# A change to a kernel

A Trainium2 kernel in raw Bass. Each change is traced through the code before it is run; then its result is given, and at the end why.

## The inputs

From the reference program:

~~~python
kernel_name = 'mk_gnn_resnorm_d2_gnn_r8_7e9587'
~~~

The reference program's inputs, by name, type and shape:

~~~text
x: float32 [12500, 96]
src: int32 [212500]
dst: int32 [212500]
edge_attr_96: float32 [212500, 96]
L0_gnn_W: float32 [96, 96]
L0_gnn_b: float32 [96]
L1_gnn_Wq: float32 [96, 96]
L1_gnn_bq: float32 [96]
L1_gnn_Wk: float32 [96, 96]
L1_gnn_bk: float32 [96]
L1_gnn_We: float32 [96, 96]
L1_gnn_be: float32 [96]
L1_gnn_Wv: float32 [96, 96]
L1_gnn_bv: float32 [96]
~~~

## The kernel

This version passes the check below. Parts that the changes do not touch are left out, as marked.

~~~python
from contextlib import ExitStack
import concourse.bass as bass
from concourse import mybir
from concourse.alu_op_type import AluOpType as ALU
FP32 = mybir.dt.float32
I32 = mybir.dt.int32
U16 = mybir.dt.uint16
BF16 = mybir.dt.bfloat16
ACT = mybir.ActivationFunctionType
AX = mybir.AxisListType
DVE_ENGINE = mybir.EngineType.DVE
PE_ENGINE = mybir.EngineType.PE
SP_ENGINE = mybir.EngineType.SP
P = 128
NODES, EDGES, D, HEADS = 12500, 212500, 96, 8
HD = D // HEADS
NT = -(-NODES // P)
ET = -(-EDGES // P)
LAST_ROWS = NODES - (NT - 1) * P
G = 4
RING = 4
BODY = G * RING
TURNS = -(-(ET + NT - 1) // BODY)
SCOLS = -(-((TURNS + 1) * BODY) // P)
STEPS = SCOLS * P
W0 = 2 * D
W1 = D + HEADS
C = 7
CHUNKS = NT // C
BLOCKS = 7
BT = NT // BLOCKS
TINY = 1e-37
EPS_MSG, EPS_LN, EPS_Z, CLIP = 1e-7, 1e-5, 1e-6, 5.0
def build(nc, x, ids, dst_last, edge_t, w0, wqkv, we, out):
    ctx = ExitStack()
    with ctx:
        def sb(name, shape, dt=FP32):
            return ctx.enter_context(nc.sbuf_tensor(name, shape, dt))
        def ps(name, shape, dt=FP32):
            return ctx.enter_context(nc.psum_tensor(name, shape, dt))
        def sem(name):
            return ctx.enter_context(nc.semaphore(name))
        table0 = nc.dram_tensor("table0", (NT * P, W0), FP32, kind="Internal").ap()
        table1 = nc.dram_tensor("table1", (NT * P, 2 * D), FP32, kind="Internal").ap()
        steps_dram = nc.dram_tensor("steps_dram", (4, STEPS), I32, kind="Internal").ap()
        xs = sb("xs", [P, NT, D])
        sums = sb("sums", [P, NT * W0])
        qs = sb("qs", [P, NT * D])
        rows = sb("rows", [P, RING, G, W0])
        onehot = sb("onehot", [P, RING, G, P])
# ... lines 51 to 56 left out
        ident = sb("ident", [P, P])
        w0_sb = sb("w0_sb", [D + 1, D])
        wqkv_sb = sb("wqkv_sb", [D + 1, 3 * D])
        we_sb = sb("we_sb", [D + 1, D])
        xt = sb("xt", [D + 1, 2, C * P])
        ys = sb("ys", [P, 2, C, D])
        bn = sb("bn", [P, C, 6])
        mv = sb("mv", [P, C, 2])
        std = sb("std", [P, C])
        scale = sb("scale", [P, 2, C, 2])
        zr = sb("zr", [P, 2, C, HEADS])
        xmax = sb("xmax", [P, BLOCKS])
        gmax = sb("gmax", [P, 3])
# ... lines 70 to 98 left out
        ea = carve(sums, [RING, G, P], parts=D + 1)
# ... lines 100 to 102 left out
        assert used[0] <= NT * W0
        sums0 = sums[:, :].rearrange("p (k c) -> p k c", c=W0)
        sums1 = sums[:, 0:NT * W1].rearrange("p (k c) -> p k c", c=W1)
        kv_ring = rows[:, :, :, :].rearrange("p a b c -> p (a b c)")[:, 0:2 * C * 2 * D].rearrange(
            "p (a k c) -> p a k c", a=2, c=2 * D)
        feat = onehot[:, :, :, :].rearrange("p a b c -> p (a b c)")[:, 0:2 * C * D].rearrange(
            "p (a k c) -> p a k c", a=2, c=D)
        banks = ps("banks", [P, 8, 512])
        flat = banks[:, :, :].rearrange("p a b -> p (a b)")
        ps_sum0 = [banks[:, 2 * b:2 * b + 2, :].rearrange("p a (c d) -> p a c d", d=256) for b in range(2)]
        ps_tr = flat[0:D, 0:C * P]
        ps_qn = banks[:, 0:2, :]
        ps_h = banks[:, 2:4, :]
        ps_kv = banks[:, 4:8, :]
        ps_e = [banks[:, b, 0:G * D] for b in range(2)]
        ps_q = [banks[:, 2 + b, 0:G * D] for b in range(2)]
        ps_t = banks[:, 4, :].rearrange("p (a b) -> p a b", b=P)
# ... lines 120 to 122 left out
        s_x = [sem(f"s_xin{b}") for b in range(BLOCKS)]
        s_w = sem("s_w")
        s_iota = sem("s_iota")
        s_dve = sem("s_dve")
        s_step = sem("s_step")
        s_ids = sem("s_ids")
        s_tin = sem("s_tin")
# ... lines 130 to 133 left out
        s_gm = sem("s_gm")
        s_gall = sem("s_gall")
        s_gneg = sem("s_gneg")
        s_m = sem("s_m")
        s_exp0 = sem("s_exp0")
        s_t0 = sem("s_t0")
        s_t0w = [sem(f"s_t0w{b}") for b in range(BLOCKS)]
# ... lines 141 to 145 left out
        s_fch = sem("s_fch")
        s_feat = sem("s_feat")
        s_ftr = sem("s_ftr")
        s_ft = sem("s_ft")
# ... lines 150 to 157 left out
        s_x1 = sem("s_x1")
        s_xcp = sem("s_xcp")
        s_ytr = sem("s_ytr")
        s_yt = sem("s_yt")
        s_qkv = sem("s_qkv")
        s_qcp = sem("s_qcp")
        s_kvcp = sem("s_kvcp")
        s_kvw = [sem(f"s_kvw{r}") for r in range(2)]
        s_zero = sem("s_zero")
        s_ones = sem("s_ones")
# ... lines 168 to 170 left out
        s_hot1 = sem("s_hot1")
# ... lines 172 to 182 left out
        s_out1 = sem("s_out1")
        s_y1 = sem("s_y1")
# ... lines 185 to 190 left out
        s_y2 = sem("s_y2")
        s_out = [sem(f"s_stored{b}") for b in range(2)]
        nodes = "(k p) c -> p k c"
        why = "the step table is clamped to the tiles when it is made"
        def step_values(engine, row, at, top):
            return nc.values_load_multi_w_load_instructions(
                step_tab[row:row + 1, bass.ds(at, G)], engines=[engine], min_val=0, max_val=top,
                skip_runtime_bounds_check_because=why)[1]
        def chunk_loop(engine, part):
            part(0, 0, 0, True, 0)
            part(1, 1, 0, True, 1)
            with engine.Fori(0, (CHUNKS - 2) // 2) as i:
                for b in range(2):
                    part(i * 2 + (2 + b), b, i + 1, True, 2)
            part(CHUNKS, 0, CHUNKS // 2, False, 2)
            part(CHUNKS + 1, 1, CHUNKS // 2, False, 3)
        block = ctx.enter_context(nc.Block())
        @block.sync
        def _(sp):
            sp.dma_start(last_i, dst_last.to_broadcast([P, ET])).then_inc(s_last, 16)
            for b in range(BLOCKS):
                sp.dma_start(xs[:, b * BT:(b + 1) * BT, :],
                             x[b * BT * P:(b + 1) * BT * P].rearrange(nodes, p=P)).then_inc(s_x[b], 16)
            sp.dma_start(w0_sb[:, :], w0).then_inc(s_w, 16)
            sp.dma_start(wqkv_sb[:, :], wqkv).then_inc(s_w, 16)
            sp.dma_start(we_sb[:, :], we).then_inc(s_w, 16)
            for b in range(BLOCKS):
                sp.wait_ge(s_t0, b + 1)
                sp.dma_start(table0[b * BT * P:(b + 1) * BT * P].rearrange(nodes, p=P),
                             sums0[:, b * BT:(b + 1) * BT]).then_inc(s_t0w[b], 16)
            sp.wait_ge(s_pack, 1)
            sp.dma_start(steps_dram.rearrange("q (j s) -> (q j) s", s=P), pack_i).then_inc(s_tab, 16)
            sp.wait_ge(s_tab, 16)
            sp.dma_start(step_tab[:, :], steps_dram).then_inc(s_tab, 16)
            with sp.Fori(0, CHUNKS // 2) as i:
                for b in range(2):
                    sp.wait_ge(s_kvcp, i * 2 + (b + 1))
                    sp.dma_start(table1[bass.ds(i * (2 * C * P) + b * C * P, C * P)].rearrange(nodes, p=P),
                                 kv_ring[:, b]).then_inc(s_kvw[b], 16)
            def load_edges(at, r):
                for u, tile in enumerate(step_values(SP_ENGINE, 3, at, ET - 1)):
                    sp.dma_start(ea[0:D, r, u, :],
                                 edge_t[bass.ds(tile, 1)].rearrange("a c e -> (a c) e")).then_inc(s_ea[r], 16)
            sp.wait_ge(s_ones, 1)
            for r in range(RING):
                load_edges(r * G, r)
            with sp.Fori(0, TURNS) as i:
                for r in range(RING):
                    sp.wait_ge(s_eu, i * RING + (r + 1))
                    load_edges(i * BODY + (BODY + r * G), r)
            for r in range(RING):
                sp.wait_ge(s_ea[r], 16 * G * (TURNS + 1))
            with sp.Fori(0, CHUNKS // 2 - 1) as i:
                for b in range(2):
                    sp.wait_ge(s_y2, i * 2 + (b + 1))
                    sp.dma_start(out[bass.ds(i * (2 * C * P) + b * C * P, C * P)].rearrange(nodes, p=P),
                                 ys[:, b]).then_inc(s_out[b], 16)
            at = (CHUNKS - 2) * C * P
            sp.wait_ge(s_y2, CHUNKS - 1)
            sp.dma_start(out[at:at + C * P].rearrange(nodes, p=P), ys[:, 0]).then_inc(s_out[0], 16)
            sp.wait_ge(s_y2, CHUNKS)
            sp.dma_start(out[at + C * P:(NT - 1) * P].rearrange(nodes, p=P), ys[:, 1, 0:C - 1]).then_inc(s_out[1], 16)
            sp.dma_start(out[(NT - 1) * P:NODES], ys[0:LAST_ROWS, 1, C - 1]).then_inc(s_out[1], 16)
            sp.wait_ge(s_out[0], 16 * CHUNKS // 2)
            sp.wait_ge(s_out[1], 16 * (CHUNKS // 2 + 1))
        @block.gpsimd
        def _(pool):
# ... lines 258 to 264 left out
            pool.wait_ge(s_iota, 5)
            pool.affine_select(out=ident[:, :], in_=ident[:, :], compare_op=ALU.is_equal, fill=0.0,
                               base=0, pattern=[[-1, P]], channel_multiplier=1).then_inc(s_iota, 1)
            def messages(b):
                pool.wait_ge(s_x[b], 16)
                pool.tensor_scalar(sums0[:, b * BT:(b + 1) * BT, D:W0], xs[:, b * BT:(b + 1) * BT], 0.0, EPS_MSG,
                                   ALU.max, ALU.add).then_inc(s_m, 1)
            for b in range(BLOCKS):
                messages(b)
            pool.wait_ge(s_gm, 1)
            pool.partition_all_reduce(gmax[:, 1:2], gmax[:, 0:1], P, bass.bass_isa.ReduceOp.max).then_inc(s_gall, 1)
            pool.wait_ge(s_step, 1)
            for j in range(SCOLS):
# ... lines 278 to 287 left out
                        pool.indirect_dma_start(out=rows[:, r, u, :], out_offset=None, in_=table0,
                                                in_offset=bass.IndirectOffsetOnAxis(ap=idx[:, r, u:u + 1], axis=0)
                                                ).then_inc(s_rows[r], 16)
            def keep(c, b):
                pool.wait_ge(s_x1, c + 1)
                pool.nop(nofuse=True)
                pool.tensor_copy(xs[:, bass.ds(c * C, C), :], ys[:, b]).then_inc(s_xcp, 1)
            with pool.Fori(0, CHUNKS // 2 - 1) as i:
                for b in range(2):
                    keep(i * 2 + b, b)
            pool.wait_ge(s_feat, CHUNKS)
            pool.memset(sums[:, 0:NT * W1], 0.0).then_inc(s_zero, 1)
            pool.wait_ge(s_zero, 1)
            pool.memset(ea[D:D + 1, :, :, :], 1.0).then_inc(s_ones, 1)
            pool.wait_ge(s_ones, 1)
            for b in range(2):
                pool.wait_ge(s_x1, CHUNKS - 1 + b)
                pool.tensor_copy(xs[:, (CHUNKS - 2 + b) * C:(CHUNKS - 1 + b) * C, :], ys[:, b]).then_inc(s_xcp, 1)
            for b in range(2):
                pool.wait_ge(s_kvw[b], 16 * (CHUNKS // 2))
            with pool.Fori(0, TURNS) as i:
                for r in range(RING):
# ... lines 310 to 312 left out
                        pool.indirect_dma_start(out=rows[:, r, u, :], out_offset=None, in_=table1,
                                                in_offset=bass.IndirectOffsetOnAxis(ap=idx[:, r, u:u + 1], axis=0)
                                                ).then_inc(s_rows1[r], 16)
            with pool.Fori(0, CHUNKS // 2) as i:
                for b in range(2):
                    pool.wait_ge(s_out1, i * 2 + (b + 1))
                    pool.nop(nofuse=True)
                    pool.tensor_tensor(ys[:, b], ys[:, b], xs[:, bass.ds(i * (2 * C) + b * C, C), :],
                                       ALU.add).then_inc(s_y1, 1)
        @block.tensor
        def _(pe):
            pe.wait_ge(s_iota, 6)
            for c in range(2 * SCOLS // 4 + 1):
                if c < 2 * SCOLS // 4:
# ... lines 327 to 343 left out
                        last = nc.tensor.matmul(ps_sum0[r % 2][:, u // 2, u % 2, 0:W0], onehot[:, r, u, :],
                                                rows[:, r, u, :], start=True, stop=True)
                    last.then_inc(s_sum, 1)
            def products(c, b, half, enters, behind):
                if enters:
                    pe.wait_ge(s_feat, c + 1)
                    if behind >= 2:
                        pe.wait_ge(s_qcp, c - 1)
                    for u in range(C):
                        last = nc.tensor.transpose(ps_tr[:, u * P:(u + 1) * P], feat[:, b, u, :], ident[:, :])
                    last.then_inc(s_ftr, 1)
                    pe.wait_ge(s_ft, c + 1)
                    if behind >= 1:
                        pe.wait_ge(s_y, c)
                    for u in range(C):
                        last = nc.tensor.matmul(ps_h[:, u // 4, (u % 4) * D:(u % 4 + 1) * D],
                                                xt[:, 0, u * P:(u + 1) * P], w0_sb[:, :], start=True, stop=True)
                    last.then_inc(s_h, 1)
                if behind in (1, 2):
                    pe.wait_ge(s_x1, c)
                    if not enters:
                        pe.wait_ge(s_qcp, c - 1)
                    for u in range(C):
                        last = nc.tensor.transpose(ps_tr[:, u * P:(u + 1) * P], ys[:, 1 - b, u, :], ident[:, :])
                    last.then_inc(s_ytr, 1)
                    pe.wait_ge(s_yt, c)
                    if behind >= 2:
                        pe.wait_ge(s_kvcp, c - 1)
                    for u in range(C):
                        node = xt[:, 1, u * P:(u + 1) * P]
                        nc.tensor.matmul(ps_qn[:, u // 4, (u % 4) * D:(u % 4 + 1) * D], node, wqkv_sb[:, 0:D],
                                         start=True, stop=True)
                        last = nc.tensor.matmul(ps_kv[:, u // 2, (u % 2) * 2 * D:(u % 2 + 1) * 2 * D], node,
                                                wqkv_sb[:, D:3 * D], start=True, stop=True)
                    last.then_inc(s_qkv, 1)
            pe.wait_ge(s_w, 48)
            chunk_loop(pe, products)
            def scores_ahead(at, r, n, turn):
                pe.wait_ge(s_hot1, n)
                for u in range(G):
                    last = nc.tensor.transpose(ps_t[:, u, :], onehot[:, r, u, :], ident[:, :])
                last.then_inc(s_tr, 1)
                pe.wait_ge(s_ea[r], turn)
                for u in range(G):
                    last = nc.tensor.matmul(ps_e[r % 2][:, u * D:(u + 1) * D], ea[:, r, u, :], we_sb[:, :],
                                            start=True, stop=True)
                last.then_inc(s_eu, 1)
                offs = step_values(PE_ENGINE, 2, at, (NT - 1) * D)
                pe.wait_ge(s_trc, n)
                for u in range(G):
                    last = nc.tensor.matmul(ps_q[r % 2][:, u * D:(u + 1) * D], onehot_t[:, r % 2, u, :],
                                            qs[:, bass.ds(offs[u], D)], start=True, stop=True)
                last.then_inc(s_qe, 1)
            def sum_values(r, n):
                pe.wait_ge(s_vals, n)
                for u in range(G):
                    last = nc.tensor.matmul(ps_sum1[r % 2][:, u, :], onehot[:, r, u, :], vals[:, r % 2, u, :],
                                            start=True, stop=True)
                last.then_inc(s_sum1, 1)
            pe.wait_ge(s_tab, 32)
            pe.wait_ge(s_ones, 1)
            pe.wait_ge(s_kvcp, CHUNKS)
            pe.wait_ge(s_qcp, CHUNKS)
            scores_ahead(0, 0, 1, 16 * G)
            for r in range(RING):
# ... lines 409 to 416 left out
            sum_values(RING - 1, TURNS * RING)
        @block.scalar
        def _(act):
            act.wait_ge(s_gneg, 1)
            for b in range(BLOCKS):
                act.wait_ge(s_m, b + 1)
                nc.scalar.activation(sums0[:, b * BT:(b + 1) * BT, 0:D], sums0[:, b * BT:(b + 1) * BT, D:W0],
                                     ACT.Exp, bias=gmax[:, 2:3]).then_inc(s_exp0, 1)
            def chunk(c, b, half, enters, behind):
                if behind in (1, 2):
                    act.wait_ge(s_var, c)
                    nc.scalar.activation(std[:, :], mv[:, :, 1], ACT.Sqrt).then_inc(s_std, 1)
                if enters:
                    act.wait_ge(s_ftr, c + 1)
                    nc.scalar.copy(xt[0:D, 0, :], ps_tr).then_inc(s_ft, 1)
                if behind in (1, 2):
                    act.wait_ge(s_scale, c)
                    for u in range(C):
                        y = ys[:, 1 - b, u, :]
                        last = nc.scalar.activation(y, y, ACT.Identity, bias=scale[:, 1 - b, u, 1:2],
                                                    scale=scale[:, 1 - b, u, 0:1])
                    last.then_inc(s_x1, 1)
                    act.wait_ge(s_ytr, c)
                    nc.scalar.copy(xt[0:D, 1, :], ps_tr).then_inc(s_yt, 1)
                    act.wait_ge(s_qkv, c)
                    kv = kv_ring[:, 1 - b]
                    if behind == 2:
                        act.wait_ge(s_kvw[b], half * 16)
                    nc.scalar.copy(kv[:, 0:6, :].rearrange("p (a k) c -> p a (k c)", a=3), ps_kv[:, 0:3, 0:4 * D])
                    nc.scalar.copy(kv[:, 6, :], ps_kv[:, 3, 0:2 * D]).then_inc(s_kvcp, 1)
            chunk_loop(act, chunk)
            def copy_onehot(b, n):
                act.wait_ge(s_tr, n)
                nc.scalar.copy(onehot_t[:, b, :, :], ps_t[:, :, :]).then_inc(s_trc, 1)
            copy_onehot(0, 1)
            with act.Fori(0, TURNS) as i:
                for r in range(RING):
                    copy_onehot((r + 1) % 2, i * RING + (r + 2))
                    act.wait_ge(s_clip, i * RING + (r + 1))
                    nc.scalar.activation(vals[:, r % 2, :, D:W1], score[:, :, :], ACT.Exp).then_inc(s_exp1, 1)
            def norm(c, b):
                act.wait_ge(s_var1, c + 1)
                nc.scalar.activation(std[:, :], mv[:, :, 1], ACT.Sqrt).then_inc(s_std1, 1)
                act.wait_ge(s_scale1, c + 1)
                for u in range(C):
                    y = ys[:, b, u, :]
                    last = nc.scalar.activation(y, y, ACT.Identity, bias=scale[:, b, u, 1:2], scale=scale[:, b, u, 0:1])
                last.then_inc(s_y2, 1)
            with act.Fori(0, CHUNKS // 2) as i:
                for b in range(2):
                    norm(i * 2 + b, b)
        @block.vector
        def _(dve):
            chain = [0]
            def link(ins):
                chain[0] += 1
                ins.then_inc(s_dve, 1)
                dve.wait_ge(s_dve, chain[0])
            V = nc.vector
# ... lines 476 to 484 left out
            def count_ended(j):
                link(V.tensor_scalar(hit, end_step, stepf[:, j:j + 1], None, ALU.is_lt, ALU.add,
                                     accum_out=cnt[:, j:j + 1]))
# ... lines 488 to 497 left out
            for j in range(7, 10):
                count_ended(j)
            dve.wait_ge(s_gall, 1)
            link(V.tensor_scalar(gmax[:, 1:2], gmax[:, 1:2], 0.0, EPS_MSG, ALU.max, ALU.add))
            V.tensor_scalar(gmax[:, 2:3], gmax[:, 1:2], -1.0, None, ALU.mult).then_inc(s_gneg, 1)
            for j in range(10, SCOLS):
                count_ended(j)
            link(V.tensor_tensor(kf, stepf, cnt, ALU.subtract))
# ... lines 506 to 514 left out
            for b in range(BLOCKS):
                dve.wait_ge(s_exp0, b + 1)
                t = sums0[:, b * BT:(b + 1) * BT]
                V.tensor_tensor(t[:, :, D:W0], t[:, :, D:W0], t[:, :, 0:D], ALU.mult).then_inc(s_t0, 1)
            dve.wait_ge(s_ids, 16 * SCOLS)
            for j in range(SCOLS):
                last = V.tensor_scalar(rel_s[:, j, :], ids_g[:, j, P:2 * P], kf[:, j:j + 1], None, ALU.subtract)
# ... lines 522 to 530 left out
                last.then_inc(s_tcp, 1)
            dve.wait_ge(s_tps, 2 * SCOLS // 4 + 1)
            V.tensor_copy(pack_i, ps_misc[0:4 * SCOLS, 0:P]).then_inc(s_pack, 1)
            def fill_slot(at, r, s):
                V.tensor_copy(idx[:, r, :], src_t[:, bass.ds(at, G)] if not isinstance(at, int) else src_t[:, at:at + G]
                              ).then_inc(s, 1)
            def make_onehot(at, r, u, n, s):
                rel = rel_t[:, bass.ds(at, n)] if not isinstance(at, int) else rel_t[:, at:at + n]
                ins = V.tensor_tensor(onehot[:, r, u:u + n, :], iota_n[:, :].unsqueeze(1).to_broadcast([P, n, P]),
                                      rel.unsqueeze(2).to_broadcast([P, n, P]), ALU.is_equal)
                if s is not None:
                    ins.then_inc(s, 1)
# ... lines 543 to 562 left out
            def statistics(b, c, s_in, s_bn, s_ag, s_var):
                def stats():
                    dve.wait_ge(s_in, c)
                    for u in range(C):
                        last = V.bn_stats(bn[:, u, :], ys[:, b, u, :])
                    last.then_inc(s_bn, 1)
                def aggregate():
                    dve.wait_ge(s_bn, c)
                    dve.nop(nofuse=True)
                    for u in range(C):
                        last = V.bn_aggr(mv[:, u, :], bn[:, u, :])
                    last.then_inc(s_ag, 1)
                def variance():
                    dve.wait_ge(s_ag, c)
                    V.tensor_scalar(mv[:, :, 1], mv[:, :, 1], EPS_LN, None, ALU.add).then_inc(s_var, 1)
                return stats, aggregate, variance
            def scales(b, c, s_std, s_rec, s_scale):
                dve.wait_ge(s_std, c)
                V.reciprocal(scale[:, b, :, 0], std[:, :]).then_inc(s_rec, 1)
                dve.wait_ge(s_rec, c)
                V.scalar_tensor_tensor(out=scale[:, b, :, 1], in0=mv[:, :, 0], scalar=-1.0, in1=scale[:, b, :, 0],
                                       op0=ALU.mult, op1=ALU.mult).then_inc(s_scale, 1)
            def nothing():
                pass
            def chunk(c, b, half, enters, behind):
                if behind >= 2:
                    dve.wait_ge(s_qkv, c - 1)
                    at = (c - 2) * (C * D)
                    q = ((lambda lo, n: qs[:, at + lo:at + lo + n]) if isinstance(c, int) else
                         (lambda lo, n: qs[:, bass.ds(at + lo, n)]))
                    V.tensor_scalar(q(0, 4 * D), ps_qn[:, 0, 0:4 * D], float(HD) ** -0.5, None, ALU.mult)
                    V.tensor_scalar(q(4 * D, 3 * D), ps_qn[:, 1, 0:3 * D], float(HD) ** -0.5, None,
                                    ALU.mult).then_inc(s_qcp, 1)
                stats = aggregate = variance = nothing
                if behind in (1, 2):
                    dve.wait_ge(s_h, c)
                    if behind == 2:
                        dve.wait_ge(s_xcp, c - 1)
                    at = c - 1
                    for lo, hi in ((0, 4), (4, C)):
                        last = V.tensor_tensor(ys[:, 1 - b, lo:hi, :], tiles(xs, at * C + lo, hi - lo),
                                               ps_h[:, lo // 4, 0:(hi - lo) * D].rearrange("p (a b) -> p a b", b=D),
                                               ALU.add)
                    last.then_inc(s_y, 1)
                    stats, aggregate, variance = statistics(1 - b, c, s_y, s_bn, s_ag, s_var)
                f = feat[:, b]
                if enters:
                    n = c * 3
                    t = tiles(sums0, c * C, C)
                    V.tensor_scalar(f, t[:, :, 0:D], TINY, None, ALU.max).then_inc(s_fch, 1)
                stats()
                if enters:
                    dve.wait_ge(s_fch, n + 1)
                    V.reciprocal(f, f).then_inc(s_fch, 1)
                aggregate()
                if enters:
                    dve.wait_ge(s_fch, n + 2)
                    V.tensor_tensor(f, f, t[:, :, D:W0], ALU.mult).then_inc(s_fch, 1)
                variance()
                if enters:
                    dve.wait_ge(s_fch, n + 3)
                    V.tensor_tensor(f, f, tiles(xs, c * C, C), ALU.add).then_inc(s_feat, 1)
                if behind in (1, 2):
                    scales(1 - b, c, s_std, s_rec, s_scale)
            def tiles(t, k, n):
                return t[:, k:k + n, :] if isinstance(k, int) else t[:, bass.ds(k, n), :]
            chunk_loop(dve, chunk)
            V.memset(zr[:, :, :, :], 0.0).then_inc(s_add1, 1)
            dve.wait_ge(s_zero, 1)
            def add_sums(at, r, n, done):
                offs = step_values(DVE_ENGINE, 1, at, (NT - 1) * W1)
                def add(u):
                    if u == 0:
                        dve.wait_ge(s_sum1, n)
                    dve.wait_ge(s_add1, done + (u + 1))
                    acc = sums[:, bass.ds(offs[u], W1)]
                    V.tensor_tensor(acc, acc, ps_sum1[r % 2][:, u, :], ALU.add).then_inc(s_add1, 1)
                return add
# ... lines 641 to 677 left out
            for u in range(G):
                add(u)
            dve.wait_ge(s_add1, TURNS * BODY + 1)
            def end_chunk(c, b, half, enters, behind):
                stats = aggregate = variance = nothing
                if behind in (1, 2):
                    stats, aggregate, variance = statistics(1 - b, c, s_y1, s_bn1, s_ag1, s_var1)
                if enters:
                    t = tiles(sums1, c * C, C)
                    n = c * 2
                    V.tensor_scalar(zr[:, b], t[:, :, D:W1], EPS_Z, None, ALU.add).then_inc(s_zch, 1)
                stats()
                if enters:
                    dve.wait_ge(s_zch, n + 1)
                    V.reciprocal(zr[:, b], zr[:, b]).then_inc(s_zch, 1)
                aggregate()
                if enters:
                    dve.wait_ge(s_zch, n + 2)
                    if behind == 2:
                        dve.wait_ge(s_out[b], half * 16)
                    V.tensor_tensor(ys[:, b].rearrange("p k (h d) -> p k h d", d=HD),
                                    t[:, :, 0:D].rearrange("p k (h d) -> p k h d", d=HD),
                                    zr[:, b].unsqueeze(3).to_broadcast([P, C, HEADS, HD]), ALU.mult).then_inc(s_out1, 1)
                variance()
                if behind in (1, 2):
                    scales(1 - b, c, s_std1, s_rec1, s_scale1)
            chunk_loop(dve, end_chunk)
def kernel(x, src, dst, edge_attr_96, L0_gnn_W, L0_gnn_b, L1_gnn_Wq, L1_gnn_bq, L1_gnn_Wk, L1_gnn_bk,
# ... lines 706 to 727 left out
    aps = [nc.dram_tensor(k, v.shape, mybir.dt.from_np(v.dtype), kind="ExternalInput").ap()
           for k, v in arrays.items()]
    out = nc.dram_tensor("out", (NODES, D), FP32, kind="ExternalOutput").ap()
# ... lines 731 to 733 left out
~~~

## The check

Each version is built for the chip and then run in the instruction-level simulator with its race detector on. The run must end, and the outputs must be finite and agree with the reference within bounds. A version can fail by a data race, a semaphore race, a deadlock, NaN or inf, wrong values, a read of memory that it has not written, or a refusal by the build. The simulator fills memory that was never written with NaN and refuses most reads of bytes that still belong to an earlier tile.

## Change 1, to the kernel above

~~~diff
--- before.py
+++ after.py
@@ -60,6 +60,7 @@
         we_sb = sb("we_sb", [D + 1, D])
         xt = sb("xt", [D + 1, 2, C * P])
         ys = sb("ys", [P, 2, C, D])
+        feat1 = sb("feat1", [P, C * D])
         bn = sb("bn", [P, C, 6])
         mv = sb("mv", [P, C, 2])
         std = sb("std", [P, C])
@@ -103,17 +104,19 @@
         assert used[0] <= NT * W0
         sums0 = sums[:, :].rearrange("p (k c) -> p k c", c=W0)
         sums1 = sums[:, 0:NT * W1].rearrange("p (k c) -> p k c", c=W1)
-        kv_ring = rows[:, :, :, :].rearrange("p a b c -> p (a b c)")[:, 0:2 * C * 2 * D].rearrange(
-            "p (a k c) -> p a k c", a=2, c=2 * D)
-        feat = onehot[:, :, :, :].rearrange("p a b c -> p (a b c)")[:, 0:2 * C * D].rearrange(
-            "p (a k c) -> p a k c", a=2, c=D)
+        rows_flat = rows[:, :, :, :].rearrange("p a b c -> p (a b c)")
+        onehot_flat = onehot[:, :, :, :].rearrange("p a b c -> p (a b c)")
+        qkv = [t[:, 0:C * 3 * D].rearrange("p (k c) -> p k c", c=3 * D) for t in (rows_flat, onehot_flat)]
+        feat = [t.rearrange("p (k c) -> p k c", c=D)
+                for t in (rows_flat[:, C * 3 * D:C * 4 * D], feat1[:, :])]
+        quot, done = ([rows_flat[:, (2 * a + b) * C * D:(2 * a + b + 1) * C * D].rearrange("p (k c) -> p k c", c=D)
+                       for b in range(2)] for a in range(2))
         banks = ps("banks", [P, 8, 512])
         flat = banks[:, :, :].rearrange("p a b -> p (a b)")
         ps_sum0 = [banks[:, 2 * b:2 * b + 2, :].rearrange("p a (c d) -> p a c d", d=256) for b in range(2)]
         ps_tr = flat[0:D, 0:C * P]
-        ps_qn = banks[:, 0:2, :]
         ps_h = banks[:, 2:4, :]
-        ps_kv = banks[:, 4:8, :]
+        ps_qkv = [banks[:, 4 + u % 4, 0:3 * D] for u in range(C)]
         ps_e = [banks[:, b, 0:G * D] for b in range(2)]
         ps_q = [banks[:, 2 + b, 0:G * D] for b in range(2)]
         ps_t = banks[:, 4, :].rearrange("p (a b) -> p a b", b=P)
@@ -123,6 +126,7 @@
         s_x = [sem(f"s_xin{b}") for b in range(BLOCKS)]
         s_w = sem("s_w")
         s_iota = sem("s_iota")
+        s_wq = sem("s_wq")
         s_dve = sem("s_dve")
         s_step = sem("s_step")
         s_ids = sem("s_ids")
@@ -134,7 +138,7 @@
         s_gm = sem("s_gm")
         s_gall = sem("s_gall")
         s_gneg = sem("s_gneg")
-        s_m = sem("s_m")
+        s_relu = sem("s_relu")
         s_exp0 = sem("s_exp0")
         s_t0 = sem("s_t0")
         s_t0w = [sem(f"s_t0w{b}") for b in range(BLOCKS)]
@@ -161,7 +165,7 @@
         s_yt = sem("s_yt")
         s_qkv = sem("s_qkv")
         s_qcp = sem("s_qcp")
-        s_kvcp = sem("s_kvcp")
+        s_ev = sem("s_ev")
         s_kvw = [sem(f"s_kvw{r}") for r in range(2)]
         s_zero = sem("s_zero")
         s_ones = sem("s_ones")
@@ -196,14 +200,17 @@
             return nc.values_load_multi_w_load_instructions(
                 step_tab[row:row + 1, bass.ds(at, G)], engines=[engine], min_val=0, max_val=top,
                 skip_runtime_bounds_check_because=why)[1]
+        qs_tiles = qs[:, :].rearrange("p (k c) -> p k c", c=D)
+        def tiles(t, k, n):
+            return t[:, k:k + n, :] if isinstance(k, int) else t[:, bass.ds(k, n), :]
         def chunk_loop(engine, part):
-            part(0, 0, 0, True, 0)
-            part(1, 1, 0, True, 1)
-            with engine.Fori(0, (CHUNKS - 2) // 2) as i:
+            for c in range(4):
+                part(c, c % 2, c // 2, True, c >= 1, c >= 2)
+            with engine.Fori(0, (CHUNKS - 4) // 2) as i:
                 for b in range(2):
-                    part(i * 2 + (2 + b), b, i + 1, True, 2)
-            part(CHUNKS, 0, CHUNKS // 2, False, 2)
-            part(CHUNKS + 1, 1, CHUNKS // 2, False, 3)
+                    part(i * 2 + (4 + b), b, i + 2, True, True, True)
+            part(CHUNKS, 0, CHUNKS // 2, False, True, True)
+            part(CHUNKS + 1, 1, CHUNKS // 2, False, False, True)
         block = ctx.enter_context(nc.Block())
         @block.sync
         def _(sp):
@@ -224,9 +231,9 @@
             sp.dma_start(step_tab[:, :], steps_dram).then_inc(s_tab, 16)
             with sp.Fori(0, CHUNKS // 2) as i:
                 for b in range(2):
-                    sp.wait_ge(s_kvcp, i * 2 + (b + 1))
+                    sp.wait_ge(s_ev, i * (2 * C) + (b + 1) * C)
                     sp.dma_start(table1[bass.ds(i * (2 * C * P) + b * C * P, C * P)].rearrange(nodes, p=P),
-                                 kv_ring[:, b]).then_inc(s_kvw[b], 16)
+                                 qkv[b][:, :, D:3 * D]).then_inc(s_kvw[b], 16)
             def load_edges(at, r):
                 for u, tile in enumerate(step_values(SP_ENGINE, 3, at, ET - 1)):
                     sp.dma_start(ea[0:D, r, u, :],
@@ -244,13 +251,13 @@
                 for b in range(2):
                     sp.wait_ge(s_y2, i * 2 + (b + 1))
                     sp.dma_start(out[bass.ds(i * (2 * C * P) + b * C * P, C * P)].rearrange(nodes, p=P),
-                                 ys[:, b]).then_inc(s_out[b], 16)
+                                 done[b]).then_inc(s_out[b], 16)
             at = (CHUNKS - 2) * C * P
             sp.wait_ge(s_y2, CHUNKS - 1)
-            sp.dma_start(out[at:at + C * P].rearrange(nodes, p=P), ys[:, 0]).then_inc(s_out[0], 16)
+            sp.dma_start(out[at:at + C * P].rearrange(nodes, p=P), done[0]).then_inc(s_out[0], 16)
             sp.wait_ge(s_y2, CHUNKS)
-            sp.dma_start(out[at + C * P:(NT - 1) * P].rearrange(nodes, p=P), ys[:, 1, 0:C - 1]).then_inc(s_out[1], 16)
-            sp.dma_start(out[(NT - 1) * P:NODES], ys[0:LAST_ROWS, 1, C - 1]).then_inc(s_out[1], 16)
+            sp.dma_start(out[at + C * P:(NT - 1) * P].rearrange(nodes, p=P), done[1][:, 0:C - 1]).then_inc(s_out[1], 16)
+            sp.dma_start(out[(NT - 1) * P:NODES], done[1][0:LAST_ROWS, C - 1]).then_inc(s_out[1], 16)
             sp.wait_ge(s_out[0], 16 * CHUNKS // 2)
             sp.wait_ge(s_out[1], 16 * (CHUNKS // 2 + 1))
         @block.gpsimd
@@ -265,12 +272,6 @@
             pool.wait_ge(s_iota, 5)
             pool.affine_select(out=ident[:, :], in_=ident[:, :], compare_op=ALU.is_equal, fill=0.0,
                                base=0, pattern=[[-1, P]], channel_multiplier=1).then_inc(s_iota, 1)
-            def messages(b):
-                pool.wait_ge(s_x[b], 16)
-                pool.tensor_scalar(sums0[:, b * BT:(b + 1) * BT, D:W0], xs[:, b * BT:(b + 1) * BT], 0.0, EPS_MSG,
-                                   ALU.max, ALU.add).then_inc(s_m, 1)
-            for b in range(BLOCKS):
-                messages(b)
             pool.wait_ge(s_gm, 1)
             pool.partition_all_reduce(gmax[:, 1:2], gmax[:, 0:1], P, bass.bass_isa.ReduceOp.max).then_inc(s_gall, 1)
             pool.wait_ge(s_step, 1)
@@ -288,21 +289,21 @@
                         pool.indirect_dma_start(out=rows[:, r, u, :], out_offset=None, in_=table0,
                                                 in_offset=bass.IndirectOffsetOnAxis(ap=idx[:, r, u:u + 1], axis=0)
                                                 ).then_inc(s_rows[r], 16)
-            def keep(c, b):
-                pool.wait_ge(s_x1, c + 1)
-                pool.nop(nofuse=True)
-                pool.tensor_copy(xs[:, bass.ds(c * C, C), :], ys[:, b]).then_inc(s_xcp, 1)
-            with pool.Fori(0, CHUNKS // 2 - 1) as i:
-                for b in range(2):
-                    keep(i * 2 + b, b)
-            pool.wait_ge(s_feat, CHUNKS)
-            pool.memset(sums[:, 0:NT * W1], 0.0).then_inc(s_zero, 1)
-            pool.wait_ge(s_zero, 1)
-            pool.memset(ea[D:D + 1, :, :, :], 1.0).then_inc(s_ones, 1)
-            pool.wait_ge(s_ones, 1)
-            for b in range(2):
-                pool.wait_ge(s_x1, CHUNKS - 1 + b)
-                pool.tensor_copy(xs[:, (CHUNKS - 2 + b) * C:(CHUNKS - 1 + b) * C, :], ys[:, b]).then_inc(s_xcp, 1)
+            def keep(c, b, half, enters, norms, leaves):
+                if leaves:
+                    pool.wait_ge(s_ev, (c - 1) * C)
+                    pool.nop(nofuse=True)
+                    pool.tensor_copy(tiles(qs_tiles, (c - 2) * C, C), qkv[b][:, :, 0:D]).then_inc(s_qcp, 1)
+                if norms:
+                    pool.wait_ge(s_x1, c)
+                    pool.nop(nofuse=True)
+                    pool.tensor_copy(tiles(xs, (c - 1) * C, C), ys[:, 1 - b]).then_inc(s_xcp, 1)
+                if not enters and norms:
+                    pool.memset(sums[:, 0:NT * W1], 0.0).then_inc(s_zero, 1)
+                    pool.wait_ge(s_zero, 1)
+                    pool.memset(ea[D:D + 1, :, :, :], 1.0).then_inc(s_ones, 1)
+                    pool.wait_ge(s_ones, 1)
+            chunk_loop(pool, keep)
             for b in range(2):
                 pool.wait_ge(s_kvw[b], 16 * (CHUNKS // 2))
             with pool.Fori(0, TURNS) as i:
@@ -313,12 +314,18 @@
                         pool.indirect_dma_start(out=rows[:, r, u, :], out_offset=None, in_=table1,
                                                 in_offset=bass.IndirectOffsetOnAxis(ap=idx[:, r, u:u + 1], axis=0)
                                                 ).then_inc(s_rows1[r], 16)
-            with pool.Fori(0, CHUNKS // 2) as i:
+            def residual(c, b):
+                pool.wait_ge(s_out1, c + 1)
+                pool.nop(nofuse=True)
+                if not isinstance(c, int):
+                    pool.wait_ge(s_y2, c - 1)
+                    pool.nop(nofuse=True)
+                pool.tensor_tensor(ys[:, b], quot[b], tiles(xs, c * C, C), ALU.add).then_inc(s_y1, 1)
+            for b in range(2):
+                residual(b, b)
+            with pool.Fori(1, CHUNKS // 2) as i:
                 for b in range(2):
-                    pool.wait_ge(s_out1, i * 2 + (b + 1))
-                    pool.nop(nofuse=True)
-                    pool.tensor_tensor(ys[:, b], ys[:, b], xs[:, bass.ds(i * (2 * C) + b * C, C), :],
-                                       ALU.add).then_inc(s_y1, 1)
+                    residual(i * 2 + b, b)
         @block.tensor
         def _(pe):
             pe.wait_ge(s_iota, 6)
@@ -344,39 +351,31 @@
                         last = nc.tensor.matmul(ps_sum0[r % 2][:, u // 2, u % 2, 0:W0], onehot[:, r, u, :],
                                                 rows[:, r, u, :], start=True, stop=True)
                     last.then_inc(s_sum, 1)
-            def products(c, b, half, enters, behind):
+            def products(c, b, half, enters, norms, leaves):
+                if leaves:
+                    pe.wait_ge(s_x1, c - 1)
+                    for u in range(C):
+                        last = nc.tensor.transpose(ps_tr[:, u * P:(u + 1) * P], ys[:, b, u, :], ident[:, :])
+                    last.then_inc(s_ytr, 1)
+                    pe.wait_ge(s_yt, c - 1)
+                    for u in range(C):
+                        if u >= 4:
+                            pe.wait_ge(s_ev, (c - 2) * C + (u - 3))
+                        nc.tensor.matmul(ps_qkv[u], xt[:, 1, u * P:(u + 1) * P], wqkv_sb[:, :],
+                                         start=True, stop=True).then_inc(s_qkv, 1)
                 if enters:
                     pe.wait_ge(s_feat, c + 1)
-                    if behind >= 2:
-                        pe.wait_ge(s_qcp, c - 1)
                     for u in range(C):
-                        last = nc.tensor.transpose(ps_tr[:, u * P:(u + 1) * P], feat[:, b, u, :], ident[:, :])
+                        last = nc.tensor.transpose(ps_tr[:, u * P:(u + 1) * P], feat[b][:, u, :], ident[:, :])
                     last.then_inc(s_ftr, 1)
                     pe.wait_ge(s_ft, c + 1)
-                    if behind >= 1:
+                    if norms:
                         pe.wait_ge(s_y, c)
                     for u in range(C):
                         last = nc.tensor.matmul(ps_h[:, u // 4, (u % 4) * D:(u % 4 + 1) * D],
                                                 xt[:, 0, u * P:(u + 1) * P], w0_sb[:, :], start=True, stop=True)
                     last.then_inc(s_h, 1)
-                if behind in (1, 2):
-                    pe.wait_ge(s_x1, c)
-                    if not enters:
-                        pe.wait_ge(s_qcp, c - 1)
-                    for u in range(C):
-                        last = nc.tensor.transpose(ps_tr[:, u * P:(u + 1) * P], ys[:, 1 - b, u, :], ident[:, :])
-                    last.then_inc(s_ytr, 1)
-                    pe.wait_ge(s_yt, c)
-                    if behind >= 2:
-                        pe.wait_ge(s_kvcp, c - 1)
-                    for u in range(C):
-                        node = xt[:, 1, u * P:(u + 1) * P]
-                        nc.tensor.matmul(ps_qn[:, u // 4, (u % 4) * D:(u % 4 + 1) * D], node, wqkv_sb[:, 0:D],
-                                         start=True, stop=True)
-                        last = nc.tensor.matmul(ps_kv[:, u // 2, (u % 2) * 2 * D:(u % 2 + 1) * 2 * D], node,
-                                                wqkv_sb[:, D:3 * D], start=True, stop=True)
-                    last.then_inc(s_qkv, 1)
-            pe.wait_ge(s_w, 48)
+            pe.wait_ge(s_wq, 1)
             chunk_loop(pe, products)
             def scores_ahead(at, r, n, turn):
                 pe.wait_ge(s_hot1, n)
@@ -402,7 +401,7 @@
                 last.then_inc(s_sum1, 1)
             pe.wait_ge(s_tab, 32)
             pe.wait_ge(s_ones, 1)
-            pe.wait_ge(s_kvcp, CHUNKS)
+            pe.wait_ge(s_ev, NT)
             pe.wait_ge(s_qcp, CHUNKS)
             scores_ahead(0, 0, 1, 16 * G)
             for r in range(RING):
@@ -417,33 +416,37 @@
             sum_values(RING - 1, TURNS * RING)
         @block.scalar
         def _(act):
+            for b in range(BLOCKS):
+                act.wait_ge(s_x[b], 16)
+                nc.scalar.activation(sums0[:, b * BT:(b + 1) * BT, D:W0], xs[:, b * BT:(b + 1) * BT],
+                                     ACT.Relu).then_inc(s_relu, 1)
             act.wait_ge(s_gneg, 1)
             for b in range(BLOCKS):
-                act.wait_ge(s_m, b + 1)
+                act.wait_ge(s_relu, b + 1)
                 nc.scalar.activation(sums0[:, b * BT:(b + 1) * BT, 0:D], sums0[:, b * BT:(b + 1) * BT, D:W0],
                                      ACT.Exp, bias=gmax[:, 2:3]).then_inc(s_exp0, 1)
-            def chunk(c, b, half, enters, behind):
-                if behind in (1, 2):
+            def chunk(c, b, half, enters, norms, leaves):
+                if leaves:
+                    act.wait_ge(s_ytr, c - 1)
+                    nc.scalar.copy(xt[0:D, 1, :], ps_tr).then_inc(s_yt, 1)
+                    if not isinstance(c, int) or c >= 4:
+                        act.wait_ge(s_kvw[b], (half - 1) * 16)
+                        act.wait_ge(s_qcp, c - 3)
+                    for u in range(C):
+                        act.wait_ge(s_qkv, (c - 2) * C + (u + 1))
+                        nc.scalar.copy(qkv[b][:, u, :], ps_qkv[u]).then_inc(s_ev, 1)
+                if enters:
+                    act.wait_ge(s_ftr, c + 1)
+                    nc.scalar.copy(xt[0:D, 0, :], ps_tr).then_inc(s_ft, 1)
+                if norms:
                     act.wait_ge(s_var, c)
                     nc.scalar.activation(std[:, :], mv[:, :, 1], ACT.Sqrt).then_inc(s_std, 1)
-                if enters:
-                    act.wait_ge(s_ftr, c + 1)
-                    nc.scalar.copy(xt[0:D, 0, :], ps_tr).then_inc(s_ft, 1)
-                if behind in (1, 2):
                     act.wait_ge(s_scale, c)
                     for u in range(C):
                         y = ys[:, 1 - b, u, :]
                         last = nc.scalar.activation(y, y, ACT.Identity, bias=scale[:, 1 - b, u, 1:2],
                                                     scale=scale[:, 1 - b, u, 0:1])
                     last.then_inc(s_x1, 1)
-                    act.wait_ge(s_ytr, c)
-                    nc.scalar.copy(xt[0:D, 1, :], ps_tr).then_inc(s_yt, 1)
-                    act.wait_ge(s_qkv, c)
-                    kv = kv_ring[:, 1 - b]
-                    if behind == 2:
-                        act.wait_ge(s_kvw[b], half * 16)
-                    nc.scalar.copy(kv[:, 0:6, :].rearrange("p (a k) c -> p a (k c)", a=3), ps_kv[:, 0:3, 0:4 * D])
-                    nc.scalar.copy(kv[:, 6, :], ps_kv[:, 3, 0:2 * D]).then_inc(s_kvcp, 1)
             chunk_loop(act, chunk)
             def copy_onehot(b, n):
                 act.wait_ge(s_tr, n)
@@ -454,17 +457,21 @@
                     copy_onehot((r + 1) % 2, i * RING + (r + 2))
                     act.wait_ge(s_clip, i * RING + (r + 1))
                     nc.scalar.activation(vals[:, r % 2, :, D:W1], score[:, :, :], ACT.Exp).then_inc(s_exp1, 1)
-            def norm(c, b):
+            def norm(c, b, half):
                 act.wait_ge(s_var1, c + 1)
                 nc.scalar.activation(std[:, :], mv[:, :, 1], ACT.Sqrt).then_inc(s_std1, 1)
+                if half is not None:
+                    act.wait_ge(s_out[b], half * 16)
                 act.wait_ge(s_scale1, c + 1)
                 for u in range(C):
-                    y = ys[:, b, u, :]
-                    last = nc.scalar.activation(y, y, ACT.Identity, bias=scale[:, b, u, 1:2], scale=scale[:, b, u, 0:1])
+                    last = nc.scalar.activation(done[b][:, u, :], ys[:, b, u, :], ACT.Identity,
+                                                bias=scale[:, b, u, 1:2], scale=scale[:, b, u, 0:1])
                 last.then_inc(s_y2, 1)
-            with act.Fori(0, CHUNKS // 2) as i:
+            for b in range(2):
+                norm(b, b, None)
+            with act.Fori(1, CHUNKS // 2) as i:
                 for b in range(2):
-                    norm(i * 2 + b, b)
+                    norm(i * 2 + b, b, i)
         @block.vector
         def _(dve):
             chain = [0]
@@ -498,8 +505,7 @@
             for j in range(7, 10):
                 count_ended(j)
             dve.wait_ge(s_gall, 1)
-            link(V.tensor_scalar(gmax[:, 1:2], gmax[:, 1:2], 0.0, EPS_MSG, ALU.max, ALU.add))
-            V.tensor_scalar(gmax[:, 2:3], gmax[:, 1:2], -1.0, None, ALU.mult).then_inc(s_gneg, 1)
+            V.tensor_scalar(gmax[:, 2:3], gmax[:, 1:2], 0.0, -1.0, ALU.max, ALU.mult).then_inc(s_gneg, 1)
             for j in range(10, SCOLS):
                 count_ended(j)
             link(V.tensor_tensor(kf, stepf, cnt, ALU.subtract))
@@ -515,7 +521,8 @@
             for b in range(BLOCKS):
                 dve.wait_ge(s_exp0, b + 1)
                 t = sums0[:, b * BT:(b + 1) * BT]
-                V.tensor_tensor(t[:, :, D:W0], t[:, :, D:W0], t[:, :, 0:D], ALU.mult).then_inc(s_t0, 1)
+                V.scalar_tensor_tensor(out=t[:, :, D:W0], in0=t[:, :, D:W0], scalar=EPS_MSG, in1=t[:, :, 0:D],
+                                       op0=ALU.add, op1=ALU.mult).then_inc(s_t0, 1)
             dve.wait_ge(s_ids, 16 * SCOLS)
             for j in range(SCOLS):
                 last = V.tensor_scalar(rel_s[:, j, :], ids_g[:, j, P:2 * P], kf[:, j:j + 1], None, ALU.subtract)
@@ -531,6 +538,8 @@
                 last.then_inc(s_tcp, 1)
             dve.wait_ge(s_tps, 2 * SCOLS // 4 + 1)
             V.tensor_copy(pack_i, ps_misc[0:4 * SCOLS, 0:P]).then_inc(s_pack, 1)
+            dve.wait_ge(s_w, 48)
+            V.tensor_scalar(wqkv_sb[:, 0:D], wqkv_sb[:, 0:D], float(HD) ** -0.5, None, ALU.mult).then_inc(s_wq, 1)
             def fill_slot(at, r, s):
                 V.tensor_copy(idx[:, r, :], src_t[:, bass.ds(at, G)] if not isinstance(at, int) else src_t[:, at:at + G]
                               ).then_inc(s, 1)
@@ -584,48 +593,38 @@
                                        op0=ALU.mult, op1=ALU.mult).then_inc(s_scale, 1)
             def nothing():
                 pass
-            def chunk(c, b, half, enters, behind):
-                if behind >= 2:
-                    dve.wait_ge(s_qkv, c - 1)
-                    at = (c - 2) * (C * D)
-                    q = ((lambda lo, n: qs[:, at + lo:at + lo + n]) if isinstance(c, int) else
-                         (lambda lo, n: qs[:, bass.ds(at + lo, n)]))
-                    V.tensor_scalar(q(0, 4 * D), ps_qn[:, 0, 0:4 * D], float(HD) ** -0.5, None, ALU.mult)
-                    V.tensor_scalar(q(4 * D, 3 * D), ps_qn[:, 1, 0:3 * D], float(HD) ** -0.5, None,
-                                    ALU.mult).then_inc(s_qcp, 1)
+            def chunk(c, b, half, enters, norms, leaves):
+                f = feat[b]
+                if enters:
+                    n = c * 3
+                    t = tiles(sums0, c * C, C)
+                    V.tensor_scalar(f, t[:, :, 0:D], TINY, None, ALU.max).then_inc(s_fch, 1)
                 stats = aggregate = variance = nothing
-                if behind in (1, 2):
+                if norms:
                     dve.wait_ge(s_h, c)
-                    if behind == 2:
-                        dve.wait_ge(s_xcp, c - 1)
-                    at = c - 1
+                    if not isinstance(c, int) or c > 2:
+                        dve.wait_ge(s_xcp, c - 2)
+                        dve.wait_ge(s_ytr, c - 2)
                     for lo, hi in ((0, 4), (4, C)):
-                        last = V.tensor_tensor(ys[:, 1 - b, lo:hi, :], tiles(xs, at * C + lo, hi - lo),
+                        last = V.tensor_tensor(ys[:, 1 - b, lo:hi, :], tiles(xs, (c - 1) * C + lo, hi - lo),
                                                ps_h[:, lo // 4, 0:(hi - lo) * D].rearrange("p (a b) -> p a b", b=D),
                                                ALU.add)
                     last.then_inc(s_y, 1)
                     stats, aggregate, variance = statistics(1 - b, c, s_y, s_bn, s_ag, s_var)
-                f = feat[:, b]
-                if enters:
-                    n = c * 3
-                    t = tiles(sums0, c * C, C)
-                    V.tensor_scalar(f, t[:, :, 0:D], TINY, None, ALU.max).then_inc(s_fch, 1)
-                stats()
                 if enters:
                     dve.wait_ge(s_fch, n + 1)
                     V.reciprocal(f, f).then_inc(s_fch, 1)
-                aggregate()
+                stats()
                 if enters:
                     dve.wait_ge(s_fch, n + 2)
                     V.tensor_tensor(f, f, t[:, :, D:W0], ALU.mult).then_inc(s_fch, 1)
-                variance()
+                aggregate()
                 if enters:
                     dve.wait_ge(s_fch, n + 3)
                     V.tensor_tensor(f, f, tiles(xs, c * C, C), ALU.add).then_inc(s_feat, 1)
-                if behind in (1, 2):
+                variance()
+                if norms:
                     scales(1 - b, c, s_std, s_rec, s_scale)
-            def tiles(t, k, n):
-                return t[:, k:k + n, :] if isinstance(k, int) else t[:, bass.ds(k, n), :]
             chunk_loop(dve, chunk)
             V.memset(zr[:, :, :, :], 0.0).then_inc(s_add1, 1)
             dve.wait_ge(s_zero, 1)
@@ -678,9 +677,9 @@
             for u in range(G):
                 add(u)
             dve.wait_ge(s_add1, TURNS * BODY + 1)
-            def end_chunk(c, b, half, enters, behind):
+            def end_chunk(c, b, half, enters, norms, leaves):
                 stats = aggregate = variance = nothing
-                if behind in (1, 2):
+                if norms:
                     stats, aggregate, variance = statistics(1 - b, c, s_y1, s_bn1, s_ag1, s_var1)
                 if enters:
                     t = tiles(sums1, c * C, C)
@@ -693,13 +692,11 @@
                 aggregate()
                 if enters:
                     dve.wait_ge(s_zch, n + 2)
-                    if behind == 2:
-                        dve.wait_ge(s_out[b], half * 16)
-                    V.tensor_tensor(ys[:, b].rearrange("p k (h d) -> p k h d", d=HD),
+                    V.tensor_tensor(quot[b].rearrange("p k (h d) -> p k h d", d=HD),
                                     t[:, :, 0:D].rearrange("p k (h d) -> p k h d", d=HD),
                                     zr[:, b].unsqueeze(3).to_broadcast([P, C, HEADS, HD]), ALU.mult).then_inc(s_out1, 1)
                 variance()
-                if behind in (1, 2):
+                if norms:
                     scales(1 - b, c, s_std1, s_rec1, s_scale1)
             chunk_loop(dve, end_chunk)
 def kernel(x, src, dst, edge_attr_96, L0_gnn_W, L0_gnn_b, L1_gnn_Wq, L1_gnn_bq, L1_gnn_Wk, L1_gnn_bk,
~~~

### Trace

Step 1. The hunks in order.
- Allocation: adds `feat1`, 672 fp32 per partition.
- Views: `qkv[0]` on `rows`, `qkv[1]` on `onehot`; `feat[0]` on `rows`, `feat[1]` on `feat1`; `quot`/`done` on `rows`; `ps_qkv` on banks 4 to 7; `ps_qn` and `ps_kv` go.
- Semaphores: `s_wq`, `s_relu` and `s_ev` appear; `s_m` and `s_kvcp` go.
- `chunk_loop`: four static parts, then a loop; flags are `enters, norms, leaves`. `tiles` moves up.
- SP: kv stores read `qkv[b]` after `s_ev`; output stores read `done`.
- Pool: `messages` goes; `keep` copies q to `qs` and y to `xs`, zeroes `sums` in part 14; `residual` reads `quot`.
- PE: qkv products run two chunks behind, per tile.
- ACT: Relu, per-tile evacuation, norm into `done`.
- DVE: negated maximum, fused epsilon, scaling of `wqkv_sb`, reordered chunk, `end_chunk` into `quot`.

Step 2. Sizes. NT is 98, CHUNKS 14, TURNS 110. `rows` holds 3072 words and `onehot` 2048. `qkv` needs 2016, so both fit. `feat[0]` is words 2016:2688 and `done[1]` ends at 2688. `ps_qkv` takes 288 fp32 of a 512-word bank. `feat1` adds 2688 bytes; the full total cannot be formed because lines are left out.

Step 3. Layer 0 arithmetic. Is dropping EPS from the exponent harmless? Before, it was (relu+eps)-(max+eps); now it is relu-max(x,0), which is equal. The value multiplied is `(relu + EPS_MSG) * exp`, as needed. ACT waits for its own `s_relu` before the Exp. Scaling `wqkv_sb[:, 0:D]` covers the bias row as well, and PE waits for `s_wq`, which follows `s_w` 48. These close.

Step 4. Loop trips. Static c=0..3, then i=0..4 gives c=4..13, then 14 and 15. Half at c=4 is 2, at 13 is 6, at 14 is 7. `leaves` at c handles chunk c-2: at c=15, chunk 13. The evacuation at c=4 waits `s_kvw[0]` 16 and `s_qcp` 1, which are chunk 0's store and copy. At c=14 it waits 96 and 11, covering chunk 10. Both are right.

Step 5. Can PE overwrite a bank of `ps_qkv`? At c=2, u=4 waits `s_ev` 1, the copy of u=0 from bank 4. At c=3, u=0 writes bank 4, last read by chunk 0's u=4. PE waits `s_yt` 2, whose copy follows all seven earlier evacuations on ACT. The Trainium skill's PSUM page calls ScalarE's queue strict FIFO, so that closes. In `ps_tr` (banks 0 and 1), each set of transposes follows PE's wait for the previous `s_ft` or `s_yt`. `ps_h` is guarded by `s_y`.

Step 6. The `ys` ring. DVE at c=3 writes `ys[0]` for chunk 2 after `s_xcp` 1 and `s_ytr` 1, the Pool copy and PE transposes of chunk 0. At c=14 it waits for 12 and 12, chunk 11. PE's transposes at c wait `s_x1` c-1, which is chunk c-2 normalised. The ring closes.

Step 7. `feat` is now written before `wait_ge(s_h, c)`. At c=2 DVE rewrites `feat[0]`. DVE already waited `s_h` 1 in part 1, and that product follows the chunk 0 transposes on PE. Closed by the previous part's wait.

Step 8. Is there a cycle? DVE part c needs `s_h` c from PE part c-1, which needs `s_ft` from ACT's `enters` in part c-1, placed before its norms. ACT's `s_var` c needs DVE part c up to the variance, and `s_feat` c+1 comes before DVE's `s_std` wait. Pool waits `s_ev` (c-1)*7 and then `s_x1` c, both reachable. No cycle shows.

Step 9. Zeroing `sums` in part 14: the removed `s_feat` wait is replaced by `s_x1` 14, which follows `s_scale` 14 on DVE, after the last feature reads. This closes.

Step 10. Who uses `onehot` at the handover to layer 1? At c=15 ACT writes `qkv[1]`, words 0:2016 of `onehot`, with chunk 13. Pool reads it in part 15, and SP reads it for the last `table1` store. The Pool order is: part 14 copies, `memset(sums...)` with `s_zero`, `memset(ea...)` with `s_ones`, then part 15's `tensor_copy` from `qkv[1][:, :, 0:D]` with `s_qcp` 14. That read comes after `s_zero`.

Step 11. What does DVE wait for before refilling `onehot`? DVE does nothing in part 15, since both `enters` and `norms` are false. It then runs the `zr` memset and `dve.wait_ge(s_zero, 1)`. Layer 1 one-hots must be made before PE's `scores_ahead(0, 0, 1, ...)`, which waits `s_hot1` 1 and transposes `onehot[:, 0, u, :]`, words 0:512. Those words overlap `qkv[1]`. PE's waits for `s_ev` NT and `s_qcp` CHUNKS hold PE only, not the DVE write. `s_hot1` is DVE's own signal and needs nothing back from PE.

Step 12. Could another wait order it? The DVE layer 1 opening lines are left out and the change does not touch them. Previously `onehot` held only `feat`, written by DVE and read by PE before `s_h` 14, so no wait on an ACT evacuation or a kv store was needed there. `s_qcp` was DVE's own, and `s_kvcp` cannot be named there since it is removed. No printed DVE wait covers `s_ev` 98, `s_qcp` 14 or `s_kvw[1]` 112. The first one-hot write is therefore unordered with ACT's writes, Pool's read and the store's read of chunk 13.

Step 13. Remaining places. Pool gathers into `rows` wait for both `s_kvw` at 112, and after its last copy from `qkv[0]`, in part 14, Pool waits for its own `s_zero` 1 and `s_ones` 1. In the last phase, DVE rewrites `quot[b]` after `stats()` waited `s_y1` c. Pool rewrites `ys[b]` after `s_y2` c-1. ACT rewrites `done[b]` after `s_out[b]` half*16: at i=1 that is 16, chunk 0 or 1 stored. These close.

Step 14. Weighing. The ranked finding is the new tenancy of `onehot` by `qkv[1]`: its chunk 13 readers run past the `s_zero` point at which DVE is released. Pool's q copy is even behind two memsets, so an actual overlap is likely as well as a formal lack of order. Wrong values could follow, but the race detector should report the conflicting access first. The doubt left is an unseen wait in the omitted DVE lines. The forecast is a data race.

Verdict before the run: it fails with a data race (chance of passing: 14 in 100).

### Result

The version failed with a data race.

~~~text
RaceCondition: Single-core race (core 0)
WRITE(onehot) without proper synchronization with prior op READ(onehot) that updates s_kvw1 to 96, but this WRITE only waited on s_kvw1 >= 80. The prior op is SDMA packets on HWDGE queue of SP (qSPDynamicHW) engines 0,1,2,3,4,5,6,7,8,9,10,11,12,13,14,15 (#31 on engine 0).
Prior Instruction I-107 :  SP DMACopy out=[dt.float32@table1_set:R[SP_tmp_105][[192, 128], [24576, 7], [1, 192]], R64[SP_bcreg1_lo:SP_bcreg1_hi]] in=[dt.float32@onehot_set+96:[[2048, 128], [288, 7], [1, 192]], R64[SP_bcreg1_lo:SP_bcreg1_hi]] queue=qSPDynamicHW mode=Copy oob_is_err=True cce_op=AluOpType.bypass single_packet=False ant_dge_precooked=True  update:S[s_kvw1]+=16
Current Instruction I-2704 : DVE TensorTensor out=[dt.float32@onehot_set:[[2048, 128], [1, 512]]] in=[dt.float32@iota_n_set:[[128, 128], [0, 4], [1, 128]], dt.bfloat16@rel_t_set:[[1792, 128], [1, 4], [0, 128]]] op=AluOpType.is_equal  update:S[s_hot1]++1
~~~

## Trying a fix

Steps 10 to 12 found it: `onehot` is rewritten (I-2704, `s_hot1`) past a store of `qkv[1]` (I-107, count 96; DVE ordered only past 80). The repair must order DVE after the last store, `s_kvw[1]` 112, and Pool's last q copy, `s_qcp` 14.

~~~diff
--- before.py
+++ after.py
@@ -629,4 +629,6 @@
             V.memset(zr[:, :, :, :], 0.0).then_inc(s_add1, 1)
             dve.wait_ge(s_zero, 1)
+            dve.wait_ge(s_qcp, CHUNKS)
+            dve.wait_ge(s_kvw[1], 16 * (CHUNKS // 2))
             def add_sums(at, r, n, done):
                 offs = step_values(DVE_ENGINE, 1, at, (NT - 1) * W1)
~~~

Seven stores bring `s_kvw[1]` to 112, and the last follows `s_ev` 98, hence ACT's writes; `s_qcp` 14 covers Pool's read. Both are final counts whose producers need nothing from DVE past its chunk loop, so no cycle arises. The layer 1 one-hots likely stand in the left-out lines after these waits. A second fault may hide in the last phase, where `quot` and `done` move onto `rows`, but its printed waits close. Chance of passing: 83 in 100.

The patched version passed the check.

With the two waits in place the detector reports no race; the patched version was not run on a chip. The patch cures the fault. The reported pair concerns the store; the version was not run without the `s_qcp` 14 wait, so the run does not show that this wait is needed. The printed code does, since nothing else orders DVE after Pool's last q copy. That the first one-hot write stands behind the waits was a guess at left-out lines, which the pass supports. The change stays whole.

## Why change 1 failed

The deciding rule is the DMA skill page's: only the full semaphore count shows that a transfer has finished, so a compute engine may refill a buffer that a store reads once it is ordered after that count. Change 1 puts `qkv[1]` in `onehot`, and DVE refills it with no such order for the last stores.

In the passing kernel `kv_ring` lay in `rows`, where Pool waits for both `s_kvw` before gathering; `onehot` carried `feat`, whose PE reads precede the `s_h` that DVE awaits. A chip could be harmed too: nothing orders DVE's one-hot write after the last two stores from `qkv[1]`, so `table1` could receive one-hot values (not run).

The trace in hindsight. The forecast was right. Steps 10 to 12 decided it: the new tenant of `onehot`, DVE released by `s_zero`, and no wait on its readers.

Step 12 is incomplete: it lists "the store's read of chunk 13". The reported pair is the chunk 11 store, 96 against an inherited 80, which the trace never derived. ACT part 13 waits for 80, and DVE inherits that through `s_x1` 14 and `s_zero`; part 14's release leaves the chunk 11 store open as well.

Steps 11 and 12 rested on left-out DVE lines for the first one-hot write. The message settles that doubt, since I-2704 is that write without the needed order. Step 13's clean findings for the last phase are consistent with the patched version passing.

To carry over. When data moves onto a buffer that a later phase refills, list every read and write of that data that may still be open, DMA stores included, and compute the semaphore value that the refilling engine really holds, by its own waits or inherited.
